# A change to a kernel

A Trainium2 kernel in raw Bass. Each change is traced through the code before it is run; then its result is given, and at the end why.

## The inputs

From the reference program:

~~~python
kernel_name = 'mk_seq_postln_d2_jaxref_r8_9ca7a5'
~~~

The reference program's inputs, by name, type and shape:

~~~text
L0_attn_x: float32 [8, 512, 128]
L0_attn_w_qkv: float32 [384, 128]
L0_attn_w_out: float32 [128, 128]
L0_attn_gamma: float32 [128]
L0_attn_beta: float32 [128]
L0_ffn_keys: float32 [16, 128]
L0_ffn_w1: float32 [16, 512, 128]
L0_ffn_b1: float32 [16, 512]
L0_ffn_w2: float32 [16, 128, 512]
L0_ffn_b2: float32 [16, 128]
L0_ffn_rw: float32 [16, 128]
L0_ffn_rb: float32 [16]
L1_attn_W_write: float32 [128, 128]
L1_attn_W_read: float32 [128, 128]
L1_attn_decay: float32 []
L1_attn_log_alpha: float32 []
L1_ffn_Wr: float32 [128, 8]
L1_ffn_Wg: float32 [8, 128, 512]
L1_ffn_Wu: float32 [8, 128, 512]
L1_ffn_Wd: float32 [8, 512, 128]
~~~

## The kernel

This version passes the check below. Parts that the changes do not touch are left out, as marked.

~~~python
from contextlib import ExitStack
import concourse.bass as bass
from concourse import mybir
F32 = mybir.dt.float32
BF16 = mybir.dt.bfloat16
U32 = mybir.dt.uint32
I32 = mybir.dt.int32
ALU = mybir.AluOpType
ACT = mybir.ActivationFunctionType
AX = mybir.AxisListType.X
P = 128
D = 128
B, L = 8, 512
T = L // P
NT = B * T
# ... lines 16 to 18 left out
WIN = [0, 96, 192, 288, 384]
QLO = [0, 112, 208, 304, 400, 512]
NW = len(WIN)
NQ = [QLO[w + 1] - QLO[w] for w in range(NW)]
# ... lines 23 to 25 left out
TILE = 256
S2 = TILE // P
HID = 512
NC_H = HID // P
CH = 512
E0, K0 = 16, 4
E1, K1 = 8, 2
# ... lines 33 to 48 stand in the diff
C_EVEN = C_CAUSAL + L
# ... lines 50 to 55 left out
PAIRS = max_tiles(E0, K0) // 2
class Chain:
    def __init__(self, eng, sem, base=0):
        self.eng, self.sem, self.base, self.n = eng, sem, base, 0
    def link(self, ins):
        ins.then_inc(self.sem, 1)
        self.n += 1
        self.eng.wait_ge(self.sem, self.base + self.n)
        return ins
# ... lines 65 to 70 left out
def bc(ap, axis, n):
    ap = ap.unsqueeze(axis)
    shape = list(ap.shape)
    shape[axis] = n
    return ap.to_broadcast(shape)
def program(nc, x_in, w_all, wq_s, wk_s, wv_t, wo_t, gamma, beta, keys_t, rw_t, rb, b1, b2,
            w_write, w_read_t, decay, log_alpha, wr, const, const_b, out):
    ctx = ExitStack()
    with ctx:
        scope = ctx
        def sb(name, shape, dt=F32):
            return scope.enter_context(nc.sbuf_tensor(name, shape, dt))
        def pb(name):
            return ctx.enter_context(nc.psum_tensor(name, [P, 512], F32))
        def sem(name):
            return ctx.enter_context(nc.semaphore(name))
        cf = sb("cf", [P, C_COLS])
        cb = sb("cb", [P, CB_COLS], BF16)
        ident = cf[:, C_IDENT:C_IDENT + P]
        neg_low = cf[:, C_NEG:C_NEG + 2]
        iota_e = cf[:, C_IOTA:C_IOTA + E0]
        base_e = cf[:, C_BASE:C_BASE + E0]
# ... lines 93 to 99 left out
        steps = cf[:, C_STEP:C_STEP + E0]
# ... lines 101 to 113 stand in the diff
        ones_f = sb("ones_f", [P, P])
# ... lines 115 to 121 left out
        dexp = sb("dexp", [P, 1])
# ... lines 123 to 133 stand in the diff
        y = sb("y", [P, T, D])
        stat2 = sb("stat2", [P, T, 6])
# ... lines 136 to 142 stand in the diff
        ix8 = sb("ix8", [P, T, 8], U32)
        dtop = sb("dtop", [P, T, K0])
# ... lines 145 to 147 left out
        idf = sb("idf", [P, T, K0])
# ... lines 149 to 153 left out
        slf = sb("slf", [P, T * K0])
        sidx = sb("sidx", [P, 2, T * K0], U32)
        cnt = sb("cnt", [P, E0])
        over = pr[:, :, :, :].rearrange("p t k e -> p (t k) e")
        ntile = sb("ntile", [P, E0])
        ntile_sum = sb("ntile_sum", [P, E0])
# ... lines 160 to 170 stand in the diff
        rstd = sb("rstd", [P, T])
# ... lines 172 to 182 left out
        rden = sb("rden", [P, G, 4])
# ... lines 184 to 192 stand in the diff
        hid = sb("hid", [P, NC_H, TILE])
        h_hi = sb("h_hi", [P, 2, NC_H, TILE], BF16)
        h_lo = sb("h_lo", [P, 2, NC_H, TILE], BF16)
        ysb = sb("ysb", [P, 2, S2, D])
# ... lines 197 to 204 stand in the diff
        stat3 = sb("stat3", [P, T, 6])
        mv3 = sb("mv3", [P, T, 2])
        ve3 = sb("ve3", [P, T])
# ... lines 208 to 217 stand in the diff
        proj = [pb("proj0"), pb("proj1")]
# ... lines 219 to 226 left out
        xt_bank, h_bank, y_bank = xbank, s_bank + t_bank, [avbank, proj[0]]
        v_bank, ws_bank, r_bank = avbank, t_bank, proj[0]
# ... lines 229 to 243 stand in the diff
                "s_ready max_done nm_ready nm_split st_ready exp_done av_ready ao_ready ao_turned "
# ... lines 245 to 260 stand in the diff
        scattered1 = pair_of("scattered1_")
        o_stored = pair_of("o_stored")
        raw_in = [sem("raw_in0"), sem("raw_in1")]
# ... lines 264 to 270 stand in the diff
        def experts_of(eng, n, p, count):
# ... lines 272 to 277 left out
        def over_tiles(eng, n, tile, ch=None, steps=0, use=True):
            more = more_pairs(eng, n)
            last_tile = 2 * more + 1
            def one(j, par, first, last, e_before, e):
# ... lines 282 to 301 left out
        def over_attention(eng, body, ch=None, steps=0):
# ... lines 303 to 316 left out
        def apart(eng):
            eng.nop(nofuse=True)
        block = ctx.enter_context(nc.Block())
        @block.sync
        def _(sp):
            for dst, src in [(xres[:, 0:T, :], x_tiles[:, 0:T, :]), (cf[:, 0:C_NMAT], const[:, 0:C_NMAT]),
# ... lines 323 to 327 left out
                sp.dma_start(dst, src).then_inc(loaded, 16)
            for dst, src in [(xres[:, T:NT, :], x_tiles[:, T:NT, :]), (wo[:, :], wo_t), (b1_sb[:, :], b1),
                             (wr_sb[:, :], wr), (cf[:, C_NMAT:C_COLS], const[:, C_NMAT:C_COLS])]:
# ... lines 331 to 337 stand in the diff
            def fill_tails(n):
                sp.wait_ge(tails_ready[n], 1)
# ... lines 340 to 346 stand in the diff
            def expert_tiles(n):
                def load(j, par):
                    row = sp.value_load(table[0:1, bass.ds(j, 1)], min_val=0, max_val=experts[n] * REGION - TILE)
# ... lines 350 to 355 stand in the diff
                        load(j + 2, par)
                sp.wait_ge(table_kept[n], 1)
# ... lines 358 to 387 stand in the diff
            def rstd_of(b):
                pool.wait_ge(var_ready, b + 1)
                pool.tensor_tensor(rstd[:, :], ve[:, :], nhalf, ALU.pow).then_inc(rstd_ready, 1)
            def low_of(win, w, g):
                pool.wait_ge(exp_done, G * win + g + 1)
                width = 4 * NQ[w]
# ... lines 394 to 405 stand in the diff
                        rstd_of(b + 2)
                    low_of(b * NW + w, w, 3)
                    if prev == 2 and w > 0:
# ... lines 409 to 420 stand in the diff
            def scatter(n, par, t, ks):
                for k in ks:
# ... lines 423 to 488 stand in the diff
            rstd_of_y(B)
            send(0, B - 2, 0)
            send(0, B - 1, 1)
            store_tiles(0)
# ... lines 493 to 507 stand in the diff
            ch = Chain(dve, dve_step)
            dve.wait_ge(loaded, 16 * LOADS)
            dve.wait_ge(init_done, 1)
            dve.tensor_tensor(keys2[:, :], keys_sb[:, 0, :], keys_sb[:, 0, :], ALU.mult).then_inc(keys_ready, 1)
# ... lines 512 to 613 left out
            def place(n, b, par):
                e_n, k_n = experts[n], top[n]
# ... lines 616 to 619 left out
                for k in range(k_n):
                    ins = dve.tensor_tensor(pr[:, :, k, 0:e_n], oh[:, :, k, :], r2[:, :, 0:e_n], ALU.mult)
                ch.link(ins)
# ... lines 623 to 631 stand in the diff
                ch.link(dve.tensor_copy(cnt[:, 0:e_n], xbank[:, 0:e_n]))
                dve.tensor_tensor(tails[0:1, 0:e_n], cnt[0:1, 0:e_n], base_e[0:1, 0:e_n], ALU.add).then_inc(tails_ready[n], 1)
# ... lines 634 to 643 left out
                ch.link(dve.tensor_scalar(tile_e[:, 2:3], tile_e[:, 2:3], float(TILE), None, ALU.mult))
                ch.link(dve.scalar_tensor_tensor(out=tile_e[:, 2:3], in0=tile_e[:, 0:1], scalar=float(REGION),
# ... lines 646 to 654 stand in the diff
                dve.tensor_copy(quads[0:1, :, 2:4], in_pairs[:, 1:PAIRS + 1, :])
                dve.tensor_copy(table[0:1, 0:2 * PAIRS + 2], xbank[0:1, P:P + 2 * PAIRS + 2])
                dve.tensor_copy(table[0:1, 2 * PAIRS + 2:2 * PAIRS + 3], xbank[0:1, 2 * P:2 * P + 1]).then_inc(table_kept[n], 1)
            def expert_tiles(n):
# ... lines 659 to 663 left out
                def split(j, par, half, src):
                    c = slice(2 * half, 2 * half + 2)
                    ch.link(dve.tensor_copy(h_hi[:, par, c, :], src[:, c, :]))
                    dve.tensor_tensor(h_lo[:, par, c, :], src[:, c, :], h_hi[:, par, c, :],
                                      ALU.subtract).then_inc(split_done[n], 1)
# ... lines 669 to 699 left out
# ... lines 700 to 724 stand in the diff
                        ch.link(ins)
                    else:
                        ins.then_inc(comb_done, 1)
                        dve.wait_ge(comb_done, B * n + b + 1)
            def y_stats():
                stats(lambda t: y[:, t, :], stat2, mv2, ve2, var2_ready)
            def norm_apply(count, dst, ready):
                dve.wait_ge(rstd2_ready, count)
                for t in range(T):
                    ins = dve.tensor_scalar(dst(t), y[:, t, :], mv2[:, t, 0:1], rstd2[:, t:t + 1],
                                            ALU.subtract, ALU.mult)
                ins.then_inc(ready, 1)
# ... lines 737 to 741 left out
            def linear_body(b, i, par, nxt, nxt2):
                def more(ks):
                    if nxt:
                        combine(0, b + 1, i + par + 1, 1 - par, ks)
                for e in range(T):
# ... lines 747 to 753 stand in the diff
                    y_stats()
                dve.wait_ge(reads_ready, b + 1)
                dve.scalar_tensor_tensor(out=y3[:, :, :].rearrange("p t d -> p (t d)"),
                                         in0=x2w[:, :, :].rearrange("p t d -> p (t d)"), scalar=2.0,
                                         in1=r_bank[:, :], op0=ALU.mult, op1=ALU.add).then_inc(y3_ready, 1)
                dve.wait_ge(y3_ready, b + 1)
                stats(lambda t: y3[:, t, :], stat3, mv3, ve3, var3_ready)
# ... lines 761 to 769 stand in the diff
# ... lines 770 to 778 left out
            def residual(b):
                dve.wait_ge(o_ready, b + 1)
                dve.scalar_tensor_tensor(out=y[:, :, :].rearrange("p t d -> p (t d)"),
                                         in0=xres[:, bass.ds(b * T, T), :].rearrange("p t d -> p (t d)"), scalar=2.0,
                                         in1=proj[0][:, :], op0=ALU.mult, op1=ALU.add).then_inc(y_ready, 1)
# ... lines 784 to 786 left out
            def normalise(b, i, par, kept=True):
# ... lines 788 to 794 stand in the diff
                    before, after = w > 0 or prev, w < NW - 1 or nxt
# ... lines 796 to 877 left out
# ... lines 878 to 884 stand in the diff
            dve.wait_ge(decay_ready, 1)
            dve.wait_ge(x1_kept, B)
            combine(0, 0, 1, 0, range(K0))
            y_stats()
# ... lines 889 to 895 stand in the diff
        @block.scalar
        def _(act):
# ... lines 898 to 916 left out
            def keep_turned(win, w):
                lo, hi = QLO[w], QLO[w + 1]
                act.wait_ge(ao_turned, win + 1)
                nc.scalar.copy(ao_t[:, lo:hi], ao_ps[:, 0:NQ[w]]).then_inc(ao_copied, 1)
            def probs(win, w, g):
# ... lines 922 to 926 left out
                nc.scalar.activation(prob_hi[:, g, 0:width], t_bank[g % 2][:, 0:width], ACT.Exp,
# ... lines 928 to 939 stand in the diff
# ... lines 940 to 944 left out
                    if w > 0 or prev:
                        keep_turned(win - 1, (w - 1) % NW)
                    if w in (0, 1, 3) and nxt:
# ... lines 948 to 953 stand in the diff
# ... lines 954 to 957 left out
                    if w == 2 and nxt:
                        half(b + 1, 4)
# ... lines 960 to 970 stand in the diff
            def expert_tiles(n):
                def hi_of(j, par):
                    act.wait_ge(g_turned[n], j + 1)
                    nc.scalar.copy(xt_hi[:, par, :], xt_bank[:, 0:TILE]).then_inc(xhi_done[n], 1)
                def tile(j, par, first, last, e_before, e):
                    if not last:
                        hi_of(j + 1, 1 - par)
                    if n == 0:
                        act.wait_ge(split_done[n], 2 * j)
                    else:
                        act.wait_ge(gated, NC_H * j)
                    for c in range(NC_H):
                        if n == 0:
                            if c % 2 == 0:
                                act.wait_ge(h_ready[n], 2 * j + c // 2 + 1)
                            ins = nc.scalar.activation(
                                act_out[:, c, :], h_bank[2 * par + c // 2][:, (c % 2) * TILE:(c % 2 + 1) * TILE],
                                ACT.Gelu, bias=b1_sb[:, bass.ds(e * NC_H + c, 1)])
                            if c % 2 == 1:
                                ins.then_inc(act_done[n], 1)
                        else:
                            act.wait_ge(h_ready[n], NC_H * j + c + 1)
                            nc.scalar.activation(act_out[:, c, :], h_bank[c][:, 0:TILE],
                                                 ACT.Silu).then_inc(act_done[n], 1)
                    if n == 1:
                        for half in range(2):
                            c = slice(2 * half, 2 * half + 2)
                            act.wait_ge(gated, NC_H * j + 2 * half + 2)
                            nc.scalar.copy(h_hi[:, par, c, :], hid[:, c, :]).then_inc(gated_high, 1)
                        if not first:
                            take_out(j - 1, 1 - par)
                def take_out(j, par):
                    act.wait_ge(yp_ready[n], j + 1)
                    act.wait_ge(y_stored[n][par], tile_rounds(j, par))
                    nc.scalar.copy(ysb[:, par, :, :], y_bank[par][:, 0:S2 * D].rearrange("p (s d) -> p s d", s=S2)
                                   ).then_inc(y_done[n], 1)
                act.wait_ge(table_kept[n], 1)
                hi_of(0, 0)
                last_tile, _ = over_tiles(act, n, tile, use=n == 0)
                if n == 1:
                    take_out(last_tile, 1)
            def keep_x2_turned(b):
                act.wait_ge(x2_turned, b + 1)
                nc.scalar.copy(x2_t[:, 1:L + 1], proj[1][:, :]).then_inc(x2_copied, 1)
            def linear_body(b, i, par, nxt, nxt2):
                act.wait_ge(vv_ready, b + 1)
                nc.scalar.copy(vv[:, :, :].rearrange("p t d -> p (t d)"), v_bank[:, :]).then_inc(vv_copied, 1)
                if nxt:
# ... lines 1019 to 1026 stand in the diff
            nc.scalar.activation(dlog[:, :], dexp[:, :], ACT.Ln, bias=1.0).then_inc(dlog_ready, 1)
            act.wait_ge(wc_ready, 1)
            nc.scalar.activation(wc[:, :], avbank[:, 0:D], ACT.Identity, scale=alpha[:, 0:1])
            act.wait_ge(init_done, 1)
# ... lines 1031 to 1033 left out
            values(0, 0)
# ... lines 1035 to 1047 stand in the diff
        @block.tensor
        def _(pe):
            pe.wait_ge(loaded, 16 * LOADS)
            pe.wait_ge(keys_ready, 1)
            pe.wait_ge(init_done, 1)
# ... lines 1053 to 1184 left out
# ... lines 1185 to 1191 stand in the diff
                for t in range(T):
                    ins = pe.matmul(dst[:, t, 0:experts[n]], x1_t[:, t * P:(t + 1) * P], (g_route, wr_sb)[n][:, :],
                                    start=True, stop=True)
                ins.then_inc(lg_ready[n], 1)
            def ranks(n, b, dst):
                e_n = experts[n]
# ... lines 1198 to 1207 left out
            def tile_table(n):
                pe.wait_ge(carry_ready[n], B)
                pe.wait_ge(rank_used[n], B)
                pe.matmul(xbank[:, 0:experts[n]], ones_b, carry_b[n][:, :], start=True, stop=True).then_inc(cnt_ready[n], 1)
# ... lines 1212 to 1215 left out
                ins.then_inc(table_turned[n], 1)
# ... lines 1217 to 1230 stand in the diff
                def outputs(j, par, e):
                    pe.wait_ge(y_done[n], j)
                    for half in range(2):
                        pe.wait_ge(split_done[n], 2 * j + half + 1)
                        for k in range(S2):
# ... lines 1236 to 1242 stand in the diff
                    ins.then_inc(yp_ready[n], 1)
                def hidden(j, par, e):
                    pe.wait_ge(xlo_done[n], j + 1)
                    for c in range(NC_H):
                        if n == 0:
                            ins = hidden_chunk(h_bank[2 * par + c // 2][:, (c % 2) * TILE:(c % 2 + 1) * TILE], W1_AT, e, c, par)
                            if c % 2 == 1:
                                ins.then_inc(h_ready[n], 1)
                        else:
                            if not (type(j) is int and j == 0):
                                pe.wait_ge(gated, NC_H * j - NC_H + c + 1)
                            hidden_chunk(h_bank[c][:, 0:TILE], WG_AT, e, c, par)
# ... lines 1255 to 1260 stand in the diff
# ... lines 1261 to 1278 left out
            def linear_body(b, i, par, nxt, nxt2):
                pe.wait_ge(x2_copied, b + 1)
                for e in range(T):
# ... lines 1282 to 1286 left out
                    if e >= 2:
                        pe.wait_ge(decayed, T * b + e - 1)
                    pe.matmul(ws_bank[e % 2][:, 0:L - e * P], x2_t[:, e * P:(e + 1) * P], x2_t[:, 1 + e * P:1 + L],
                              start=True, stop=True).then_inc(ws_ready, 1)
                pe.wait_ge(vv_copied, b + 1)
# ... lines 1292 to 1298 stand in the diff
                    turn_x2(b + 1)
# ... lines 1300 to 1330 left out
    row = np.arange(P)
# ... lines 1332 to 1399 left out
~~~

## The check

Each version is built for the chip and then run in the instruction-level simulator with its race detector on. The run must end, and the outputs must be finite and agree with the reference within bounds. A version can fail by a data race, a semaphore race, a deadlock, NaN or inf, wrong values, a read of memory that it has not written, or a refusal by the build. The simulator fills memory that was never written with NaN and refuses most reads of bytes that still belong to an earlier tile.

## Change 1, to the kernel above

~~~diff
--- before.py
+++ after.py
@@ -33,16 +33,19 @@
 REGION = B * L + TILE
 W_COLS = 2 * E0 * HID + 3 * E1 * HID
 CHUNKS = W_COLS // CH
-CPB = CHUNKS // B
+CHUNKS_0 = 2 * E0 * HID // CH
+CPB_0 = CHUNKS_0 // B
+CPB_1 = (CHUNKS - CHUNKS_0) // B
+XW = D + 1
 W1_AT, W2_AT = 0, E0 * HID
-WG_AT = 2 * E0 * HID
-WU_AT = WG_AT + E1 * HID
-WD_AT = WU_AT + E1 * HID
+WG_AT = 0
+WU_AT = E1 * HID
+WD_AT = 2 * E1 * HID
 SCALE = float(HD) ** -0.5
 DEPTH_SCALE = 12.0 ** -0.5
-DVE_STEPS = 26
+DVE_STEPS = 25
 STACK_BANK = [1, 1, 0, 1, 1, 0, 1, 0]
-DVE_STEPS_1 = 21
+DVE_STEPS_1 = 20
 DVE_STEPS_2 = 4
 C_IDENT, C_NEG, C_IOTA, C_BASE, C_NHALF, C_ROW, C_STEP = 0, 128, 130, 146, 162, 166, 167
 C_NMAT, C_CAUSAL = 183, 183 + L
@@ -101,13 +104,9 @@
         nmat = cf[:, C_NMAT:C_NMAT + L]
         even = cf[:, C_EVEN:C_EVEN + 1]
         causal = cf[:, C_CAUSAL:C_CAUSAL + L]
-        w_hi = sb("w_hi", [P, W_COLS], BF16)
-        w_lo = sb("w_lo", [P, W_COLS], BF16)
+        w0_hi = sb("w0_hi", [P, 2 * E0 * HID], BF16)
+        w0_lo = sb("w0_lo", [P, 2 * E0 * HID], BF16)
         w_raw = sb("w_raw", [P, 2, CH])
-        wqs = sb("wqs", [P, 512])
-        wks = sb("wks", [P, 512])
-        wv = sb("wv", [P, P])
-        wo = sb("wo", [P, P])
         gb = sb("gb", [P, 2])
         keys_sb = sb("keys_sb", [P, 2, E0])
         keys2 = sb("keys2", [P, E0])
@@ -123,11 +122,9 @@
         dlog = sb("dlog", [P, 1])
         alpha = sb("alpha", [P, 1])
         wc = sb("wc", [P, D])
-        zeros = sb("zeros", [P, S2 * D])
+        tail_rows = sb("tail_rows", [P, S2, XW])
+        decay_m = sb("decay_m", [P, L])
         xres = sb("xres", [P, NT, D])
-        sres = [sb("sres0", [P, NT, K0]), sb("sres1", [P, NT, K1])]
-        eres = [sb("eres0", [P, NT, K0]), sb("eres1", [P, NT, K1])]
-        gres = [sb("gres0", [P, NT, K0], U32), sb("gres1", [P, NT, K1], U32)]
         wres = sb("wres", [P, NT, K0])
         carry = [sb("carry0", [P, E0]), sb("carry1", [P, E1])]
         carry_b = [sb("carry0_b", [P, E0], BF16), sb("carry1_b", [P, E1], BF16)]
@@ -136,7 +133,7 @@
         mv2 = sb("mv2", [P, T, 2])
         ve2 = sb("ve2", [P, T])
         rstd2 = sb("rstd2", [P, T])
-        x1w = sb("x1w", [P, 2, T, D])
+        x1p = sb("x1p", [P, 2, T, K0, XW])
         x1_t = y[:, :, :].rearrange("p t d -> p (t d)")
         lg = sb("lg", [P, T, E0])
         mx8 = sb("mx8", [P, T, 8])
@@ -160,11 +157,14 @@
         past = sb("past", [P, E0])
         past_n = sb("past_n", [P, E0])
         tile_e = sb("tile_e", [P, 8])
-        shift = sb("shift", [P, E0])
         table = sb("table", [1, 2 * PAIRS + 3], I32)
         quads = sb("quads", [1, PAIRS, 4], I32)
         tails = sb("tails", [1, E0], I32)
         scope = ExitStack()
+        wqs = sb("wqs", [P, 512])
+        wks = sb("wks", [P, 512])
+        wv = sb("wv", [P, P])
+        wo = sb("wo", [P, P])
         stat = sb("stat", [P, T, 6])
         mv = sb("mv", [P, T, 2])
         ve = sb("ve", [P, T])
@@ -184,9 +184,13 @@
         ao = sb("ao", [P, D])
         ao_t = sb("ao_t", [P, L])
         scope.close()
+        scope = ctx
+        w1_hi = sb("w1_hi", [P, 3 * E1 * HID], BF16)
+        w1_lo = sb("w1_lo", [P, 3 * E1 * HID], BF16)
         scope = ExitStack()
-        choice = sb("choice", [P, NT * K0, E0])
-        xg = sb("xg", [P, 2, S2, D])
+        xg = sb("xg", [P, 2, S2, XW])
+        to_rows = sb("to_rows", [P, 2 * S2 * (PAIRS + 1)], U32)
+        to_now = sb("to_now", [P, 2, S2], U32)
         xt_hi = sb("xt_hi", [P, 2, TILE], BF16)
         xt_lo = sb("xt_lo", [P, 2, TILE], BF16)
         act_out = sb("act_out", [P, NC_H, TILE])
@@ -197,8 +201,7 @@
         b2_sb = sb("b2_sb", [P, E0, D])
         scope.close()
         scope = ExitStack()
-        gat = sb("gat", [P, 2, T, K0, D])
-        gidx = sb("gidx", [P, 2, T * K0], U32)
+        gat0 = sb("gat0", [P, 2, T, K0, D])
         wsel = sb("wsel", [P, T, K0])
         x2w = sb("x2w", [P, T, D])
         y3 = sb("y3", [P, T, D])
@@ -208,10 +211,15 @@
         rstd3 = sb("rstd3", [P, T])
         x2_t = sb("x2_t", [P, L + 1])
         vv = sb("vv", [P, T, D])
-        pm = sb("pm", [P, T, L])
-        decay_m = sb("decay_m", [P, L])
+        pm = [sb(f"pm{e}", [P, L - e * P]) for e in range(T)]
+        scope.close()
+        scope = ExitStack()
+        gat1 = sb("gat1", [P, 2, T, K1, D])
+        wsel1 = sb("wsel1", [P, T, K1])
         ow = sb("ow", [P, 2, T, D])
         scope.close()
+        gat, wsels = [gat0, gat1], [wsel, wsel1]
+        w_hi, w_lo = [w0_hi, w1_hi], [w0_lo, w1_lo]
         s_bank = [pb("s0"), pb("s1")]
         t_bank = [pb("t0"), pb("t1")]
         avbank = pb("avbank")
@@ -229,15 +237,16 @@
         tiles = [max_tiles(E0, K0), max_tiles(E1, K1)]
         experts = [E0, E1]
         top = [K0, K1]
-        xs = [nc.dram_tensor(f"xs{n}", [experts[n] * REGION, D], F32).ap() for n in range(2)]
-        ys = [nc.dram_tensor(f"ys{n}", [(tiles[n] + 2) * TILE, D], F32).ap() for n in range(2)]
+        xs = [nc.dram_tensor(f"xs{n}", [experts[n] * REGION, XW], F32).ap() for n in range(2)]
+        yt = [nc.dram_tensor(f"yt{n}", [B * L * top[n] + TILE, D], F32).ap() for n in range(2)]
         (loaded, loaded_act, loaded_later, hi_done, lo_done, pool_step, dve_step, routes_ready, init_done, var_ready, rstd_ready, v_high, low_even, low_odd, gated, gated_high,
          xhat_ready, xhat_turned, xn_ready, proj_ready, half_ready, stack_ready, v_ready, v_copied,
          s_ready, max_done, nm_ready, nm_split, st_ready, exp_done, av_ready, ao_ready, ao_turned,
          ao_copied, o_ready, y_ready, var2_ready, rstd2_ready, x1_ready, x1_turned, x1_copied, x1_kept,
          stored, keys_ready, wc_ready, gamma_ready, decay_ready, expd_ready,
          y2_ready, var3_ready, rstd3_ready, x2_ready, x2_turned, x2_copied, vv_ready, vv_copied,
-         ws_ready, decayed, reads_ready, y3_ready, comb_done, out_ready, yf_ready, dlog_ready) = [
+         ws_ready, decayed, reads_ready, y3_ready, comb_done, out_ready, yf_ready, dlog_ready, x1_spread,
+         to_init) = [
             sem(n) for n in (
                 "loaded loaded_act loaded_later hi_done lo_done pool_step dve_step routes_ready init_done var_ready rstd_ready v_high low_even low_odd gated gated_high "
                 "xhat_ready xhat_turned xn_ready proj_ready half_ready stack_ready v_ready v_copied "
@@ -245,16 +254,17 @@
                 "ao_copied o_ready y_ready var2_ready rstd2_ready x1_ready x1_turned x1_copied x1_kept "
                 "stored keys_ready wc_ready gamma_ready decay_ready expd_ready "
                 "y2_ready var3_ready rstd3_ready x2_ready x2_turned x2_copied vv_ready vv_copied "
-                "ws_ready decayed reads_ready y3_ready comb_done out_ready yf_ready dlog_ready").split()]
+                "ws_ready decayed reads_ready y3_ready comb_done out_ready yf_ready dlog_ready x1_spread "
+                "to_init").split()]
         def pair_of(name):
             return [sem(name + "0"), sem(name + "1")]
         (lg_ready, d_ready, e_ready, mask_ready, rank_ready, rank_used, slots_ready, carry_ready, cnt_ready,
          table_ready, table_turned, table_kept, tails_ready, tails_stored, g_turned, xhi_done, xlo_done,
-         h_ready, act_done, split_done, yp_ready, y_done, tile_step, rows_ready, slot_settled) = [
+         h_ready, act_done, split_done, yp_ready, y_done, tile_step, to_ready, all_stored) = [
             pair_of(n) for n in (
                 "lg_ready d_ready e_ready mask_ready rank_ready rank_used slots_ready carry_ready cnt_ready "
                 "table_ready table_turned table_kept tails_ready tails_stored g_turned xhi_done xlo_done "
-                "h_ready act_done split_done yp_ready y_done tile_step rows_ready slot_settled").split()]
+                "h_ready act_done split_done yp_ready y_done tile_step to_ready all_stored").split()]
         xg_loaded = [pair_of("xg_loaded0_"), pair_of("xg_loaded1_")]
         y_stored = [pair_of("y_stored0_"), pair_of("y_stored1_")]
         gathered = [pair_of("gathered0_"), pair_of("gathered1_")]
@@ -264,7 +274,7 @@
         scattered = [sem("scattered0"), sem("scattered1")]
         x_tiles = x_in.rearrange("b (t p) d -> p (b t) d", p=P)
         def tile_rounds(j, par):
-            return 8 * (j - par)
+            return 8 * S2 * (j - par)
         def more_pairs(eng, n):
             return eng.value_load(table[0:1, 2 * PAIRS + 2:2 * PAIRS + 3], min_val=B * L * top[n] // (2 * TILE) - 1,
                                   max_val=tiles[n] // 2 - 1)
@@ -331,7 +341,7 @@
                 sp.dma_start(dst, src).then_inc(loaded_later, 16)
             for k in range(2):
                 sp.dma_start(w_raw[:, k, :], w_all[:, k * CH:(k + 1) * CH]).then_inc(raw_in[k], 16)
-            with sp.Fori(1, CHUNKS // 2) as c:
+            with sp.Fori(1, CHUNKS_0 // 2 + 1) as c:
                 for k in range(2):
                     sp.wait_ge(lo_done, 2 * c + k - 1)
                     sp.dma_start(w_raw[:, k, :], w_all[:, bass.ds((2 * c + k) * CH, CH)]).then_inc(raw_in[k], 16)
@@ -340,7 +350,7 @@
                 for e in range(experts[n]):
                     row = sp.value_load(tails[0:1, e:e + 1], min_val=e * REGION, max_val=e * REGION + B * L)
                     sp.dma_start(xs[n][bass.ds(row, TILE), :].rearrange("(p s) d -> p (s d)", s=S2),
-                                 zeros[:, :]).then_inc(tails_stored[n], 16)
+                                 tail_rows[:, :, :].rearrange("p s d -> p (s d)")).then_inc(tails_stored[n], 16)
                 sp.wait_ge(tails_stored[n], 16 * experts[n])
                 for par in range(2):
                     sp.wait_ge((scattered, scattered1)[n][par], 8 * B * T * top[n])
@@ -350,6 +360,10 @@
                     sp.dma_start(xg[:, par, :, :].rearrange("p s d -> p (s d)"),
                                  xs[n][bass.ds(row, TILE), :].rearrange("(p s) d -> p (s d)", s=S2)
                                  ).then_inc(xg_loaded[n][par], 16)
+                    with nc.allow_non_contiguous_dma(reason="one word of each row"):
+                        sp.dma_start(to_rows[:, bass.ds(S2 * j, S2)],
+                                     xs[n][bass.ds(row, TILE), D:XW].bitcast(U32).rearrange("(p s) o -> p (s o)", s=S2)
+                                     ).then_inc(xg_loaded[n][par], 16)
                 def tile(j, par, first, last, e_before, e):
                     if not last:
                         sp.wait_ge(g_turned[n], j + 1)
@@ -358,30 +372,54 @@
                 load(0, 0)
                 load(1, 1)
                 over_tiles(sp, n, tile, use=False)
-                with sp.Fori(more_pairs(sp, n) + 1, tiles[n] // 2 + 1) as p:
-                    for par in range(2):
-                        sp.dma_start(ys[n][bass.ds((2 * p + par) * TILE, TILE), :].rearrange("(p s) d -> p (s d)", s=S2),
-                                     zeros[:, :]).then_inc(slot_settled[n], 16)
+            def load_outputs(n, b):
+                sp.dma_start(gat[n][:, b % 2, :, :, :],
+                             yt[n][b * L * top[n]:(b + 1) * L * top[n], :].rearrange("(t p k) d -> p t k d", t=T, p=P)
+                             ).then_inc(gathered[n][b % 2], 16)
             sp.wait_ge(x1_ready, B)
             sp.dma_start(b2_sb[:, :, :].rearrange("p e d -> p (e d)"), b2.to_broadcast([P, E0 * D])).then_inc(loaded, 16)
             fill_tails(0)
             expert_tiles(0)
+            sp.wait_ge(all_stored[0], 1)
+            for b in range(2):
+                load_outputs(0, b)
+            for b in range(B):
+                if b + 2 < B:
+                    sp.wait_ge(comb_done, b + 1)
+                    load_outputs(0, b + 2)
+                for c in range(CHUNKS_0 + CPB_1 * b + 2, min(CHUNKS_0 + CPB_1 * (b + 1) + 2, CHUNKS)):
+                    sp.wait_ge(lo_done, c - 1)
+                    sp.dma_start(w_raw[:, c % 2, :], w_all[:, c * CH:(c + 1) * CH]).then_inc(raw_in[c % 2], 16)
             fill_tails(1)
             expert_tiles(1)
+            sp.wait_ge(all_stored[1], 1)
+            for b in range(2):
+                load_outputs(1, b)
             for b in range(B):
+                if b + 2 < B:
+                    sp.wait_ge(comb_done, B + b + 1)
+                    load_outputs(1, b + 2)
                 sp.wait_ge(out_ready, b + 1)
                 sp.dma_start(out[b].rearrange("(t p) d -> p t d", p=P), ow[:, b % 2, :, :]).then_inc(o_stored[b % 2], 16)
             for par in range(2):
                 sp.wait_ge(o_stored[par], 8 * B)
         @block.gpsimd
         def _(pool):
+            def rows_from(n):
+                k_n = top[n]
+                for par in range(2):
+                    ins = pool.iota(x1p[:, par, :, 0:k_n, D:XW].bitcast(I32), [[P * k_n, T], [1, k_n]],
+                                    base=(par - 2) * L * k_n, channel_multiplier=k_n)
+                return ins
             pool.memset(nm_t[:, :], 0.0)
             pool.memset(prob_hi[:, :, :], 1.0)
             pool.memset(prob_lo[:, :, :], 0.0)
             for n in range(2):
                 pool.memset(carry[n][:, :], 0.0)
                 pool.memset(carry_b[n][:, :], 0.0)
-            pool.memset(zeros[:, :], 0.0)
+            pool.memset(tail_rows[:, :, 0:D], 0.0)
+            pool.iota(tail_rows[:, :, D:XW].bitcast(I32), [[1, S2]], base=B * L * K0, channel_multiplier=S2)
+            rows_from(0)
             pool.memset(ones_f[:, :], 1.0)
             pool.memset(v2[:, :, :, :, HD:V1], 1.0).then_inc(init_done, 1)
             pool.wait_ge(loaded, 16 * LOADS)
@@ -394,12 +432,12 @@
                 pool.tensor_tensor(prob_lo[:, g, 0:width], prob[:, g % 2, 0:width], prob_hi[:, g, 0:width],
                                    ALU.subtract).then_inc(low_odd, 1)
             def body(b, i, par, prev, nxt, nxt2):
-                done = 0
                 for w in range(NW):
                     low_of(b * NW + w, w, 1)
                     if prev == 2 and w > 0:
                         if w == 1:
                             pool.wait_ge(slots_ready[0], b - 1)
+                            pool.wait_ge(x1_spread, b - 1)
                             apart(pool)
                         scatter(0, par, w - 1, range(0, K0 // 2))
                     if w == 3 and nxt2:
@@ -409,12 +447,11 @@
                         scatter(0, par, w - 1, range(K0 // 2, K0))
                     if w == 1 and prev:
                         rstd_of_y(b)
-                    for k in range(done, done + (2 if w >= 2 * NW - CPB else 1)):
-                        pool.wait_ge(hi_done, CPB * b + k + 1)
-                        at = (b * CPB + k) * CH
-                        pool.tensor_tensor(w_lo[:, bass.ds(at, CH)], w_raw[:, (par * CPB + k) % 2, :],
-                                           w_hi[:, bass.ds(at, CH)], ALU.subtract).then_inc(lo_done, 1)
-                        done = k + 1
+                    if w < CPB_0:
+                        pool.wait_ge(hi_done, CPB_0 * b + w + 1)
+                        at = (b * CPB_0 + w) * CH
+                        pool.tensor_tensor(w0_lo[:, bass.ds(at, CH)], w_raw[:, w % 2, :],
+                                           w0_hi[:, bass.ds(at, CH)], ALU.subtract).then_inc(lo_done, 1)
             def rstd_of_y(count):
                 pool.wait_ge(var2_ready, count)
                 pool.tensor_tensor(rstd2[:, :], ve2[:, :], nhalf, ALU.pow).then_inc(rstd2_ready, 1)
@@ -423,66 +460,50 @@
                     at = t * top[n] + k
                     pool.indirect_dma_start(
                         out=xs[n][:, :], out_offset=bass.IndirectOffsetOnAxis(sidx[:, par, at:at + 1], 0),
-                        in_=x1w[:, par, t, :], in_offset=None).then_inc((scattered, scattered1)[n][par], 16)
+                        in_=x1p[:, par, t, k, :], in_offset=None).then_inc((scattered, scattered1)[n][par], 16)
             def send(n, b, par):
                 pool.wait_ge(slots_ready[n], b + 1)
+                pool.wait_ge(x1_spread, B * n + b + 1)
                 apart(pool)
                 for t in range(T):
                     scatter(n, par, t, range(top[n]))
             def rstd_of_y3(b):
                 pool.wait_ge(var3_ready, b + 1)
                 pool.tensor_tensor(rstd3[:, :], ve3[:, :], nhalf, ALU.pow).then_inc(rstd3_ready, 1)
-            def gather(n, b, par):
-                gather_rows(n, b, par)
-                fetch(n, par, 0, T * top[n])
-            def gather_rows(n, b, par):
-                k_n = top[n]
-                apart(pool)
-                pool.tensor_copy(gidx[:, par, 0:T * k_n].rearrange("p (t k) -> p t k", t=T),
-                                 gres[n][:, bass.ds(b * T, T), :]).then_inc(pool_step, 1)
-                pool.wait_ge(pool_step, B * n + b + 1)
-                apart(pool)
-            def fetch(n, par, lo, hi):
-                k_n = top[n]
-                for at in range(lo, hi):
-                    pool.indirect_dma_start(
-                        out=gat[:, par, at // k_n, at % k_n, :], out_offset=None, in_=ys[n][:, :],
-                        in_offset=bass.IndirectOffsetOnAxis(gidx[:, par, at:at + 1], 0)).then_inc(gathered[n][par], 16)
+            def low_weights(b, i, par, k):
+                c = CPB_1 * b + k
+                pool.wait_ge(hi_done, CHUNKS_0 + c + 1)
+                pool.tensor_tensor(w1_lo[:, bass.ds(c * CH, CH)], w_raw[:, (par * CPB_1 + k) % 2, :],
+                                   w1_hi[:, bass.ds(c * CH, CH)], ALU.subtract).then_inc(lo_done, 1)
             def linear_body(b, i, par, nxt, nxt2):
-                if nxt2:
-                    pool.wait_ge(comb_done, b + 1)
-                    gather_rows(0, b + 2, par)
-                    fetch(0, par, 0, 2)
                 if nxt:
                     rstd_of_y(B + b + 2)
-                if nxt2:
-                    fetch(0, par, 2, 4)
                 rstd_of_y3(b)
-                if nxt2:
-                    fetch(0, par, 4, T * K0)
+                for k in range(CPB_1):
+                    low_weights(b, i, par, k)
                 send(1, b, par)
             def final_body(b, i, par, nxt, nxt2):
-                if nxt:
-                    pool.wait_ge(comb_done, B + b)
-                    gather(1, b + 1, 1 - par)
                 rstd_of_y(2 * B + b + 1)
             def store_tiles(n):
-                def rows(j):
-                    return ys[n][bass.ds(j * TILE, TILE), :].rearrange("(p s) d -> p (s d)", s=S2)
                 def tile(j, par, first, last, e_before, e):
+                    pool.wait_ge(xg_loaded[n][par], tile_rounds(j, par) + 16 * S2)
+                    pool.wait_ge(y_stored[n][par], tile_rounds(j, par))
+                    pool.tensor_copy(to_now[:, par, :], to_rows[:, bass.ds(S2 * j, S2)]).then_inc(to_ready[n], 1)
+                    pool.wait_ge(to_ready[n], j + 1)
                     pool.wait_ge(y_done[n], j + 1)
                     apart(pool)
-                    pool.dma_start(rows(j), ysb[:, par, :, :].rearrange("p s d -> p (s d)")).then_inc(y_stored[n][par], 16)
-                    pool.sem_inc(slot_settled[n], 16)
+                    for s in range(S2):
+                        pool.indirect_dma_start(
+                            out=yt[n][:, :], out_offset=bass.IndirectOffsetOnAxis(to_now[:, par, s:s + 1], 0),
+                            in_=ysb[:, par, s, :], in_offset=None).then_inc(y_stored[n][par], 16)
                 pool.wait_ge(table_kept[n], 1)
                 over_tiles(pool, n, tile, use=False)
             def outputs_stored(n):
                 more = more_pairs(pool, n)
                 for par in range(2):
-                    pool.wait_ge(y_stored[n][par], 16 * more + 16)
-                pool.wait_ge(slot_settled[n], 16 * (tiles[n] + 2))
-                pool.wait_ge(xg_loaded[n][0], 16 * more + 32)
-                pool.wait_ge(rows_ready[n], 1)
+                    pool.wait_ge(y_stored[n][par], 16 * S2 * more + 16 * S2)
+                pool.wait_ge(xg_loaded[n][0], 16 * S2 * more + 32 * S2)
+                pool.sem_inc(all_stored[n], 1)
             rstd_of(0)
             rstd_of(1)
             over_attention(pool, body)
@@ -493,15 +514,11 @@
             outputs_stored(0)
             apart(pool)
             pool.memset(x2_t[:, 0:1], 0.0).then_inc(init_done, 1)
-            gather(0, 0, 0)
-            gather_rows(0, 1, 1)
-            fetch(0, 1, 0, 8)
+            rows_from(1).then_inc(to_init, 1)
             rstd_of_y(B + 1)
-            fetch(0, 1, 8, T * K0)
             over_batches(pool, linear_body)
             store_tiles(1)
             outputs_stored(1)
-            gather(1, 0, 0)
             over_batches(pool, final_body)
         @block.vector
         def _(dve):
@@ -623,9 +640,9 @@
                 ch.link(dve.tensor_reduce(slf[:, 0:T * k_n].rearrange("p (t k) -> p t k", t=T),
                                           pr[:, :, 0:k_n, 0:e_n], AX.X, ALU.add))
                 dve.tensor_copy(sidx[:, par, 0:T * k_n], slf[:, 0:T * k_n]).then_inc(slots_ready[n], 1)
-                dve.tensor_copy(eres[n][:, bass.ds(b * T, T), :], idf[:, :, 0:k_n])
-                ch.link(dve.tensor_copy(sres[n][:, bass.ds(b * T, T), :],
-                                        slf[:, 0:T * k_n].rearrange("p (t k) -> p t k", t=T)))
+            def next_rows(n, par):
+                rows = x1p[:, par, :, 0:top[n], D:XW].bitcast(I32)
+                dve.tensor_scalar(rows, rows, 2 * L * top[n], None, ALU.add)
             def tile_table(n):
                 e_n = experts[n]
                 dve.wait_ge(cnt_ready[n], 1)
@@ -646,9 +663,6 @@
                                                  in1=tile_e[:, 2:3], op0=ALU.mult, op1=ALU.add))
                 dve.tensor_tensor(tile_e[:, 4:5], tile_e[:, 0:1], tile_e[:, 3:4], ALU.mult)
                 dve.tensor_tensor(tile_e[:, 5:6], tile_e[:, 2:3], tile_e[:, 3:4], ALU.mult).then_inc(table_ready[n], 1)
-                ch.link(dve.tensor_tensor(shift[:, 0:e_n], ntile_sum[:, 0:e_n], ntile[:, 0:e_n], ALU.subtract))
-                ch.link(dve.tensor_scalar(shift[:, 0:e_n], shift[:, 0:e_n], float(TILE), None, ALU.mult))
-                ch.link(dve.tensor_tensor(shift[:, 0:e_n], shift[:, 0:e_n], base_e[:, 0:e_n], ALU.subtract))
                 dve.wait_ge(table_turned[n], 1)
                 in_pairs = xbank[0:1, 0:P].rearrange("o (p two) -> o p two", two=2)
                 dve.tensor_copy(quads[0:1, :, 0:2], in_pairs[:, 0:PAIRS, :])
@@ -700,25 +714,15 @@
                 else:
                     dve.wait_ge(split_done[n], 2 * last_tile + 2)
                     apart(dve)
-            def output_rows(n):
-                e_n, m = experts[n], NT * top[n]
-                sel_e = choice[:, 0:m, 0:e_n]
-                ch.link(dve.tensor_tensor(sel_e, bc(iota_e[:, 0:e_n], 1, m),
-                                          bc(eres[n][:, :, :].rearrange("p t k -> p (t k)"), 2, e_n), ALU.is_equal))
-                ch.link(dve.tensor_tensor(sel_e, sel_e, bc(shift[:, 0:e_n], 1, m), ALU.mult))
-                rows = eres[n][:, :, :].rearrange("p t k -> p (t k)")
-                ch.link(dve.tensor_reduce(rows, sel_e, AX.X, ALU.add))
-                ch.link(dve.tensor_tensor(rows, rows, sres[n][:, :, :].rearrange("p t k -> p (t k)"), ALU.add))
-                dve.tensor_copy(gres[n][:, :, :].rearrange("p t k -> p (t k)"), rows).then_inc(rows_ready[n], 1)
             def combine(n, b, count, par, ks):
-                k_n = top[n]
+                k_n, wsel = top[n], wsels[n]
                 if 0 in ks:
-                    ch.link(dve.tensor_copy(wsel[:, :, 0:k_n], wres[:, bass.ds(b * T, T), 0:k_n]))
-                    dve.wait_ge(gathered[n][par], 16 * T * k_n * count)
+                    ch.link(dve.tensor_copy(wsel[:, :, :], wres[:, bass.ds(b * T, T), 0:k_n]))
+                    dve.wait_ge(gathered[n][par], 16 * count)
                 for k in ks:
                     for t in range(T):
                         before = xres[:, b * T + t, :] if k == 0 else y[:, t, :]
-                        ins = dve.scalar_tensor_tensor(out=y[:, t, :], in0=gat[:, par, t, k, :],
+                        ins = dve.scalar_tensor_tensor(out=y[:, t, :], in0=gat[n][:, par, t, k, :],
                                                        scalar=wsel[:, t, k:k + 1], in1=before,
                                                        op0=ALU.mult, op1=ALU.add)
                     if k < k_n - 1:
@@ -747,7 +751,7 @@
                     if e == 2:
                         more((0, 1))
                     dve.wait_ge(ws_ready, T * b + e + 1)
-                    dve.tensor_tensor(pm[:, e, 0:L - e * P], ws_bank[e % 2][:, 0:L - e * P],
+                    dve.tensor_tensor(pm[e][:, :], ws_bank[e % 2][:, 0:L - e * P],
                                       decay_m[:, 0:L - e * P], ALU.mult).then_inc(decayed, 1)
                 more((2, 3))
                 if nxt:
@@ -761,9 +765,11 @@
                 if nxt:
                     x2_apply(b + 1)
                 dve.wait_ge(scattered1[par], 16 * T * K1 * i)
+                dve.wait_ge(to_init, 1)
+                next_rows(1, par)
                 dve.wait_ge(rstd3_ready, b + 1)
                 for t in range(T):
-                    ins = dve.tensor_scalar(x1w[:, par, t, :], y3[:, t, :], mv3[:, t, 0:1], rstd3[:, t:t + 1],
+                    ins = dve.tensor_scalar(x1p[:, par, t, 0, 0:D], y3[:, t, :], mv3[:, t, 0:1], rstd3[:, t:t + 1],
                                             ALU.subtract, ALU.mult)
                 ins.then_inc(x1_ready, 1)
                 take_logits(1, b)
@@ -788,7 +794,8 @@
                 if kept:
                     dve.wait_ge(x1_kept, b - 1)
                 dve.wait_ge(scattered[par], 16 * T * K0 * i)
-                norm_apply(b + 1, lambda t: x1w[:, par, t, :], x1_ready)
+                next_rows(0, par)
+                norm_apply(b + 1, lambda t: x1p[:, par, t, 0, 0:D], x1_ready)
             def body(b, i, par, prev, nxt, nxt2):
                 for w in range(NW):
                     win = b * NW + w
@@ -878,7 +885,6 @@
             take_ranks(0, B - 1, rk_ps)
             place(0, B - 1, 1)
             tile_table(0)
-            output_rows(0)
             expert_tiles(0)
             dve.wait_ge(expd_ready, 1)
             dve.tensor_tensor(decay_m[:, :], decay_m[:, :], causal, ALU.mult).then_inc(decay_ready, 1)
@@ -889,7 +895,6 @@
             x2_apply(0)
             over_batches(dve, counted(linear_body, DVE_STEPS_1))
             tile_table(1)
-            output_rows(1)
             expert_tiles(1)
             dve.wait_ge(x1_kept, 2 * B)
             over_batches(dve, counted(final_body, DVE_STEPS_2))
@@ -928,12 +933,16 @@
                                      scale=SCALE).then_inc(exp_done, 1)
             def keep(b, par):
                 nc.scalar.copy(xres[:, bass.ds(b * T, T), :],
-                               x1w[:, par, :, :]).then_inc(x1_kept, 1)
+                               x1p[:, par, :, 0, 0:D]).then_inc(x1_kept, 1)
+            def spread(n, par):
+                for t in range(T):
+                    ins = nc.scalar.copy(x1p[:, par, t, 1:top[n], 0:D],
+                                         bc(x1p[:, par, t, 0, 0:D], 1, top[n] - 1))
+                ins.then_inc(x1_spread, 1)
             def copy_x1(b):
                 act.wait_ge(x1_turned, b + 1)
                 nc.scalar.copy(x1_t, proj[0][:, :]).then_inc(x1_copied, 1)
             def body(b, i, par, prev, nxt, nxt2):
-                done = 0
                 for w in range(NW):
                     win = b * NW + w
                     if w == 0 and nxt:
@@ -948,6 +957,7 @@
                         half(b + 1, (0, 1, None, 7)[w])
                     if w == 2 and prev:
                         copy_x1(b - 1)
+                        spread(0, 1 - par)
                     probs(win, w, 2)
                     probs(win, w, 3)
                     if w == 4 and prev:
@@ -960,11 +970,10 @@
                         half(b + 1, 5)
                     if w == 3 and nxt:
                         values(b + 1, 1 - par)
-                    for k in range(done, done + (2 if w >= 2 * NW - CPB else 1)):
-                        act.wait_ge(raw_in[(par * CPB + k) % 2], 16 * (CPB * i + (par * CPB + k) // 2 + 1))
-                        nc.scalar.copy(w_hi[:, bass.ds((b * CPB + k) * CH, CH)],
-                                       w_raw[:, (par * CPB + k) % 2, :]).then_inc(hi_done, 1)
-                        done = k + 1
+                    if w < CPB_0:
+                        act.wait_ge(raw_in[w % 2], 16 * (CPB_0 // 2 * b + w // 2 + 1))
+                        nc.scalar.copy(w0_hi[:, bass.ds((b * CPB_0 + w) * CH, CH)],
+                                       w_raw[:, w % 2, :]).then_inc(hi_done, 1)
             def route(n, b):
                 act.wait_ge(d_ready[n], b + 1)
                 nc.scalar.activation(etop[:, :, 0:top[n]], dtop[:, :, 0:top[n]], ACT.Exp).then_inc(e_ready[n], 1)
@@ -1019,8 +1028,14 @@
                     keep_x2_turned(b + 1)
                 act.wait_ge(x1_turned, B + b + 1)
                 nc.scalar.copy(x1_t, xbank[:, :]).then_inc(x1_copied, 1)
+                spread(1, par)
                 keep(b, par)
                 route(1, b)
+                for k in range(CPB_1):
+                    at = par * CPB_1 + k
+                    act.wait_ge(raw_in[at % 2], 16 * (CHUNKS_0 // 2 + CPB_1 * i + at // 2 + 1))
+                    nc.scalar.copy(w1_hi[:, bass.ds((CPB_1 * b + k) * CH, CH)],
+                                   w_raw[:, at % 2, :]).then_inc(hi_done, 1)
             nc.scalar.activation(dexp[:, :], dec[:, 0:1], ACT.Exp, scale=-1.0).then_inc(gamma_ready, 1)
             nc.scalar.activation(alpha[:, :], dec[:, 1:2], ACT.Exp).then_inc(gamma_ready, 1)
             act.wait_ge(gamma_ready, 2)
@@ -1035,13 +1050,14 @@
             over_attention(act, body)
             keep_turned(B * NW - 1, NW - 1)
             copy_x1(B - 1)
+            spread(0, 1)
             route(0, B - 1)
             keep(B - 1, 1)
-            expert_tiles(0)
             act.wait_ge(dlog_ready, 1)
-            act.wait_ge(init_done, 2)
             act.wait_ge(loaded_later, 16 * LOADS_LATER)
             nc.scalar.activation(decay_m[:, :], nmat, ACT.Exp, scale=dlog[:, 0:1]).then_inc(expd_ready, 1)
+            expert_tiles(0)
+            act.wait_ge(init_done, 2)
             keep_x2_turned(0)
             over_batches(act, linear_body)
             expert_tiles(1)
@@ -1185,7 +1201,7 @@
             def turn_x1(count, par, bank):
                 pe.wait_ge(x1_ready, count)
                 for t in range(T):
-                    ins = pe.transpose(bank[:, t * P:(t + 1) * P], x1w[:, par, t, :], ident)
+                    ins = pe.transpose(bank[:, t * P:(t + 1) * P], x1p[:, par, t, 0, 0:D], ident)
                 ins.then_inc(x1_turned, 1)
             def logits(n, b, dst):
                 pe.wait_ge(x1_copied, B * n + b + 1)
@@ -1217,14 +1233,14 @@
                 pe.wait_ge(table_kept[n], 1)
             def expert_tiles(n):
                 def turn_rows(j, par):
-                    pe.wait_ge(xg_loaded[n][par], 8 * (j - par) + 16)
+                    pe.wait_ge(xg_loaded[n][par], tile_rounds(j, par) + 16 * S2)
                     pe.wait_ge(xlo_done[n], j)
                     for k in range(S2):
-                        ins = pe.transpose(xt_bank[:, k * P:(k + 1) * P], xg[:, par, k, :], ident)
+                        ins = pe.transpose(xt_bank[:, k * P:(k + 1) * P], xg[:, par, k, 0:D], ident)
                     ins.then_inc(g_turned[n], 1)
                 def hidden_chunk(dst, w_at, e, c, par):
                     at = e * HID + (w_at + c * P)
-                    w_h, w_l = w_hi[:, bass.ds(at, P)], w_lo[:, bass.ds(at, P)]
+                    w_h, w_l = w_hi[n][:, bass.ds(at, P)], w_lo[n][:, bass.ds(at, P)]
                     pe.matmul(dst, w_h, xt_hi[:, par, :], start=True, stop=False)
                     pe.matmul(dst, w_h, xt_lo[:, par, :], start=False, stop=False)
                     return pe.matmul(dst, w_l, xt_hi[:, par, :], start=False, stop=True)
@@ -1236,7 +1252,7 @@
                             dst, rows = y_bank[par][:, k * D:(k + 1) * D], slice(k * P, (k + 1) * P)
                             for c in (2 * half, 2 * half + 1):
                                 at = e * HID + ((W2_AT, WD_AT)[n] + c * D)
-                                w_h, w_l = w_hi[:, bass.ds(at, D)], w_lo[:, bass.ds(at, D)]
+                                w_h, w_l = w_hi[n][:, bass.ds(at, D)], w_lo[n][:, bass.ds(at, D)]
                                 for m, (x, w) in enumerate(((h_hi, w_h), (h_hi, w_l), (h_lo, w_h))):
                                     ins = pe.matmul(dst, x[:, par, c, rows], w, start=(c == 0 and m == 0 and k == 0),
                                                     stop=True, skip_group_check=True)
@@ -1255,6 +1271,7 @@
                             hidden_chunk(h_bank[c][:, TILE:2 * TILE], WU_AT, e, c, par).then_inc(h_ready[n], 1)
                 more = more_pairs(pe, n)
                 e0, e1 = experts_of(pe, n, 0, 2)
+                pe.wait_ge(lo_done, (CHUNKS_0, CHUNKS)[n])
                 turn_rows(0, 0)
                 turn_rows(1, 1)
                 hidden(0, 0, e0)
@@ -1292,7 +1309,7 @@
                 for c in range(T):
                     pe.wait_ge(decayed, T * b + c + 1)
                     for e in range(c + 1):
-                        ins = pe.matmul(r_bank[:, c * P:(c + 1) * P], pm[:, e, (c - e) * P:(c - e + 1) * P],
+                        ins = pe.matmul(r_bank[:, c * P:(c + 1) * P], pm[e][:, (c - e) * P:(c - e + 1) * P],
                                         vv[:, e, :], start=e == 0, stop=e == c)
                 ins.then_inc(reads_ready, 1)
                 if nxt:
~~~

### Trace

1. The hunks, in order.
- Constants: `CHUNKS_0`, `CPB_0`, `CPB_1`, `XW = D + 1`; `WG_AT`, `WU_AT`, `WD_AT` rebased; `DVE_STEPS` 25 and 20.
- SBUF: `w0_*` persistent, `w1_*` over the closed attention scope. `wqs/wks/wv/wo` move into that scope. `tail_rows` replaces `zeros`, `x1p` replaces `x1w`, and `decay_m` becomes persistent. `sres/eres/gres/shift/choice/gidx` go; `to_rows`, `to_now`, `gat0`, `gat1`, `wsel1` and split `pm` arrive.
- DRAM: `xs` rows are 129 words, and `yt` is indexed by token and choice.
- Semaphores: `x1_spread`, `to_init`, `to_ready`, `all_stored` added; `rows_ready`, `slot_settled` removed.
- sync: chunk loop to 33, later chunks in the per-batch loop, tails from `tail_rows`, a second DMA per tile load, `load_outputs`.
- gpsimd: `rows_from`, `low_weights`, and an indirect scatter in `store_tiles`. The gathers go.
- vector: `next_rows`, `combine` on `gat[n]`, `output_rows` gone.
- scalar: `spread`, weight highs for layer 1, `decay_m` computed earlier.
- tensor: `w_hi[n]`, `w_lo[n]`, a `lo_done` wait, `pm[e]`.

2. Chunk numbers. `W_COLS` = 16384 + 12288 = 28672, so `CHUNKS` = 56, `CHUNKS_0` = 32, `CPB_0` = 4, `CPB_1` = 3. `Fori(1, 17)` loads chunks 2 to 33, and chunk m waits `lo_done` m-1, which is chunk m-2 finished. Later, b=0 loads 34..36, b=1 loads 37..39, and b=7 loads only 55. No chunk is missing.

3. Does each reader take the right chunk? In attention, chunk 4b+w is the (2b + w//2 + 1)th in slot w%2, matching `16 * (CPB_0 // 2 * b + w // 2 + 1)`. In the linear loop, with b = 2i + par, the chunk is 32 + 6i + at and its count is 16 + 3i + at//2 + 1, as written. For b=7, k=2: at = 5, i = 3, count 16+9+2+1 = 28, the last of 28 loads in slot 1. Only one load per slot is in flight, since m waits for m-2's low part.

4. Can SP and the linear loop block each other? SP at b=0 waits `comb_done` 1, given by `combine(0, 0, ...)` before the loop, then `lo_done` 33 to 35 from batch 0. `low_weights` for batch 0 needs only chunks 32 to 34; chunk 34 needs `lo_done` 33, given by k=0. For batch 7, chunk 55 waits `lo_done` 54, chunk 53's, given by the k=0 trip. SP reaches `comb_done` b+1 because `combine(0, b)` runs in vector batch b-1, or before the loop for b=0. No cycle appears.

5. Weights on old attention bytes. `w1_hi` is first written in `linear_body(0)`, after `expert_tiles(0)` on scalar, and `w1_lo` after `outputs_stored(0)` on gpsimd. Attention results have fed every tile by then. The rebased offsets 0, 4096, 8192 fit 12288 columns. `pe.wait_ge(lo_done, 56)` orders the reads, and each low part waited on its high part.

6. Row words for layer 0. `rows_from(0)` writes (par-2)·2048 + 512t + 4p + k; `next_rows` adds 4096. Batch 0 gives 0 + (128t+p)·4 + k, batch 1 gives 2048 + the same, batch 7 starts at 14336. `load_outputs` unpacks `(t p k)`, which agrees. The integers stay far below 2^24, so VectorE's fp32 arithmetic is exact, as the Trainium skill's VectorE page says of integers. `next_rows` follows the `scattered[par]` wait, and `init_done` covers the first read.

7. `spread`. It copies choice 0 into 1..k-1 after `x1_turned`, hence after `x1_ready`. Scattering batch b-2 waits `x1_spread` b-1, and the sends wait B·n+b+1: 7 and 8 for the last two of layer 0, 9 to 16 for layer 1. The vector engine overwrites only after those scatters land. For layer 1, `rows_from(1)` runs after `outputs_stored(0)`, and `dve.wait_ge(to_init, 1)` precedes `next_rows(1, par)`. Closed.

8. Chain counts: `place` lost exactly one `ch.link` (the `sres` copy), so 26→25 and 21→20 agree. The `shift` links and `output_rows` lie outside the counted bodies.

9. Tile load counts. Two DMAs of 16 give 32 = 16·S2 per load; `tile_rounds` is 16(j-par) = 32 per round of two tiles. For j=0 the wait is 32, for j=2 it is 64. `outputs_stored` expects (more+2)·32 on slot 0, which includes the one load past the last tile. `to_rows` reaches column 2(2·PAIRS)+1, inside 4·(PAIRS+1). `to_now` is rewritten only after `y_stored[n][par]` for the previous round.

10. Does `gat0` overwrite live expert buffers? `load_outputs(0, ...)` waits `all_stored[0]`, posted after gpsimd has seen all of `y_stored` and the extra `xg_loaded`. Those stores depend on the last PE, scalar and vector work. For layer 1 the same wait precedes `gat1`. The reuse of slot b%2 waits for `comb_done`.

11. Where do padding rows go? Their word comes from `pool.iota(tail_rows[:, :, D:XW]..., base=B * L * K0, channel_multiplier=S2)`: 8·512·4 = 16384, plus 2p + s, so 16384..16639. `yt0` has 16384 + 256 = 16640 rows. Layer 0 stays inside, in its dump rows.

12. Is that word changed before layer 1? `fill_tails(1)` sends the same `tail_rows` into `xs[1]`. The only writers of `tail_rows` in the diff are the initial memset and iota; `rows_from(1)` rewrites only `x1p`, and `next_rows` touches only `x1p`. `yt1` has `B * L * top[1] + TILE` = 8·512·2 + 256 = 8448 rows, its dump rows being 8192..8447. Padding words for layer 1 are still 16384..16639, at least 7936 rows past its end.

13. Are those words used? Each expert's rows are followed by 256 tail rows starting at its count. A tile takes 256 rows, so a count that is not a multiple of 256 puts tail rows in its last tile. Eight layer-1 experts share 8192 routed rows; avoiding every tail row would need every count to be a multiple of 256 and no padding tile. Example: count 1000 gives four tiles, the last with 232 real and 24 tail rows. `load` copies word 128 into `to_rows`, `store_tiles(1)` copies it to `to_now`, and `out=yt[n][:, :]` with `IndirectOffsetOnAxis(to_now[...], 0)` addresses row 16384 or more of an 8448-row tensor. The call passes no bound or skip argument.

14. Remaining places. `pm[e]` widths 512, 384, 256, 128 cover the slices up to (c-e+1)·128. Moving `decay_m`'s Exp before the tiles is safe because it is persistent and `nmat` waits `loaded_later`. SBUF growth of `x1p` (16512 against 4096 bytes) is small beside the 49152 bytes of `w1` weights overlaid on attention scratch. Dump rows may be written by neighbouring tiles together, but nothing reads them: `load_outputs` stops at B·L·k.

15. Weighing. The pipeline, weights and layer-0 routing hold up. The one fault is certain for ordinary routing: layer-1 tail rows carry layer 0's dump index, outside `yt1`. It should be met in the first layer-1 tile that contains padding, before any output of the final phase. The forecast is an out-of-bounds indirect write; the residual doubt is whether the simulator silently drops such a row.

Verdict before the run: it reads memory that it has not written, or goes out of bounds (chance of passing: 10 in 100).

### Result

The version failed with a data race.

~~~text
RaceCondition: Single-core race (core 0)
WRITE(yt0) without proper synchronization with prior op WRITE(yt0) that updates y_stored0_0 to 224, but this WRITE only waited on y_stored0_0 >= 192. Both are SDMA packets (numbered per (queue, engine) ring, over the whole run, in the order their producers registered them): prior is packet #153 on SWDGE queue 0 (qPoolDynamic) engine 7; current is packet #154 on SWDGE queue 0 (qPoolDynamic) engine 8: different SDMA engines of one queue, and nothing but a waited semaphore orders packets across engines. Remedy: wait the earlier DMA's semaphore before issuing the later one, or keep every packet of [cut]
Prior Instruction I-1594 :  PL DMACopy out=[dt.float32@yt0_set:[[128, 16640], [1, 128]]] in=[dt.float32@ysb_set+128:[[512, 128], [1, 128]], dt.uint32@to_now_set+1:[[4, 128], [1, 1]], R[Pool_last_index_1592]] queue=qPoolDynamic mode=Copy oob_is_err=True cce_op=AluOpType.bypass single_packet=False ant_dge_precooked=False  update:S[y_stored0_0]+=16
Current Instruction I-1567 :  PL DMACopy out=[dt.float32@yt0_set:[[128, 16640], [1, 128]]] in=[dt.float32@ysb_set+256:[[512, 128], [1, 128]], dt.uint32@to_now_set+2:[[4, 128], [1, 1]], R[Pool_last_index_1565]] queue=qPoolDynamic mode=Copy oob_is_err=True cce_op=AluOpType.bypass single_packet=False ant_dge_precooked=False  update:S[y_stored0_1]+=16
~~~

## Trying a fix

The prior write reads `ysb_set+128` and `to_now_set+1`: slot 0, s=1, ending at 224, so tile 12. The current one reads +256 and +2: slot 1, s=0, so tile 13. Its last wait on `y_stored0_0` is tile 12's own 192. Each expert's tail repeats dump words 16384+q, so last tiles of two experts share rows, and an odd count shifts q between the s columns. Step 14 dismissed this because nothing reads them. The new `store_tiles` scatter set it off; tile j must wait for tile j-1's stores on the other slot, 16j + 16·par. Waiting there needs no wider tail buffer. Separately, steps 12 and 13 hold: layer 1 reuses words 16384..16639 against 8448 rows, so both `yt` need `B * L * K0 + TILE` rows.

~~~diff
--- before.py
+++ after.py
@@ -239,5 +239,5 @@
         top = [K0, K1]
         xs = [nc.dram_tensor(f"xs{n}", [experts[n] * REGION, XW], F32).ap() for n in range(2)]
-        yt = [nc.dram_tensor(f"yt{n}", [B * L * top[n] + TILE, D], F32).ap() for n in range(2)]
+        yt = [nc.dram_tensor(f"yt{n}", [B * L * K0 + TILE, D], F32).ap() for n in range(2)]
         (loaded, loaded_act, loaded_later, hi_done, lo_done, pool_step, dve_step, routes_ready, init_done, var_ready, rstd_ready, v_high, low_even, low_odd, gated, gated_high,
          xhat_ready, xhat_turned, xn_ready, proj_ready, half_ready, stack_ready, v_ready, v_copied,
@@ -491,4 +491,5 @@
                     pool.tensor_copy(to_now[:, par, :], to_rows[:, bass.ds(S2 * j, S2)]).then_inc(to_ready[n], 1)
                     pool.wait_ge(to_ready[n], j + 1)
+                    pool.wait_ge(y_stored[n][1 - par], tile_rounds(j, par) + 16 * S2 * par)
                     pool.wait_ge(y_done[n], j + 1)
                     apart(pool)
~~~

Tile 13 now waits for 224, and tile 14 waits for 224 on slot 1, so every earlier scatter has landed before another tile writes a dump row. The two scatters of one tile name different rows. The waited DMAs are already issued, so no cycle arises. The taller `yt1` takes DRAM only and holds word 16639. Unprinted lines choose the padding tile's row, likely row 0, and layer 1 has not yet run; those are the main risks. Chance of passing: 77 in 100.

The patched version passed the check.

The run confirms that the two hunks together pass; neither was tested alone, and the patched version was not run on a chip. The added wait cures the race but adds more order than needed: it also holds back full tiles, whose rows are distinct, and gives up the overlap of one tile's scatters with the next tile's. "last tiles of two experts share rows" holds only where both are partly filled. "likely row 0" guesses at left-out lines. The taller `yt1` mends layer 1's rows.

## Why change 1 failed

The deciding rule comes from the message, and the Trainium skill's DMA page agrees: sharing a queue does not order writes on different SDMA engines; waiting the earlier DMA's semaphore before issuing the later one does.

Before the change, `store_tiles` wrote tile j to its own rows of `ys[n]`, from `j * TILE`, so neighbouring tiles in flight never met.

On a chip this race would spoil only dump rows, which `load_outputs` never reads. For this pair only the checker objects.

The trace in hindsight. Step 14 went wrong: "Dump rows may be written by neighbouring tiles together, but nothing reads them". It saw the collision, then assumed that unread bytes excuse unordered writes; the check fails any data race. Step 11 had the numbers, closing on "Layer 0 stays inside" without asking how many tiles use those rows. Step 9 recounted `tile_rounds` without noting that the other parity stays in flight.

Step 15 ranked layer 1 first, although `store_tiles(0)` runs earlier and needs only two overlapping padded tiles. It called layer 0 routing sound.

The second fault, in steps 12 and 13, follows from the printed code, and the message shows `oob_is_err=True`. No run reached it unpatched. The patched version still sends layer 0's words, but its taller `yt1` has rows for them, so they stay in bounds.

To carry over. When padding rows of several tiles are scattered to shared dump rows, check write against write between the tiles in flight: waits kept per parity leave neighbours unordered, and the checker objects even if nothing reads the rows.
